# A change to a kernel

A Trainium2 kernel in Tile. Each change is traced through the code before it is run; then its result is given, and at the end why.

## The inputs

From the reference program:

~~~python
kernel_name = 'mk_adj_resnorm_d2_adj_512_b29884'
def setup_inputs(seed: int = 0):
    np.random.seed(seed)
    _w = jnp.asarray
    def _rec_inputs():
        import jax
        import jax.numpy as jnp
        _gk = jax.random.key(seed)
        x = -0.0005207 + 1.001 * jax.random.normal(jax.random.fold_in(_gk, 1), (4096, 512), jnp.float32)
        _a = jax.random.bernoulli(jax.random.fold_in(_gk, 2), 0.0078125, (4096, 4096))
        _af = _a.astype(jnp.float32)
        adj = _af
        return x, adj
    x, adj = _rec_inputs()
    def _L0_gnn_setup():
        import jax, jax.numpy as jnp
        import numpy as np
        N = 4096
        IN = 512
        D = 128
        H = 4
        SLOPE = 0.2
        NEG = -1e+30
        key = jax.random.key(seed)
        ks = jax.random.split(key, 8)
        stdv = 1.0 / np.sqrt(H * D)
        inputs = jax.random.normal(ks[0], (N, IN), jnp.float32)
        adjacency = jax.random.randint(ks[1], (N, N), 0, 2).astype(jnp.float32)
        weight = jax.random.uniform(ks[2], (IN, H * D), jnp.float32, -stdv, stdv)
        weight_u = jax.random.uniform(ks[3], (H, D, 1), jnp.float32, -1.0, 1.0)
        weight_v = jax.random.uniform(ks[4], (H, D, 1), jnp.float32, -1.0, 1.0)
        bias = jax.random.uniform(ks[5], (1, H * D), jnp.float32, -stdv, stdv)
        proj_w = jax.random.normal(ks[6], (IN, H * D), jnp.float32) * 0.02
        proj_b = jnp.zeros((H * D,), jnp.float32)
        return {'inputs': inputs, 'adjacency': adjacency, 'weight': weight, 'weight_u': weight_u, 'weight_v': weight_v, 'bias': bias, 'proj_w': proj_w, 'proj_b': proj_b}
    _L0_gnn_all = _L0_gnn_setup()
    _L0_gnn_in = {k: v for k, v in _L0_gnn_all.items() if k in ('weight', 'weight_u', 'weight_v', 'bias', 'proj_w', 'proj_b', )}
    del _L0_gnn_all
    def _L1_gnn_setup():
        import jax, jax.numpy as jnp
        import numpy as np
        N = 4096
        INPUT_DIM = 512
        KEY_DIM = 64
        OUT_DIM = 512
        N_HEADS = 8
        IDENTITY_BIAS = 0.01
        MASK_VAL = 1e+16
        def _xavier(key, shape, gain=np.sqrt(2.0)):
            std = gain * np.sqrt(2.0 / (shape[-2] + shape[-1]))
            return jax.random.normal(key, shape, dtype=jnp.float32) * np.float32(std)
        key = jax.random.key(seed)
        kx, ka, kk, kq, kv, ko = jax.random.split(key, 6)
        node_matrix = jax.random.normal(kx, (N, INPUT_DIM), dtype=jnp.float32)
        adjacency_matrix = jax.random.bernoulli(ka, 0.01, (N, N)).astype(jnp.float32)
        Wks = _xavier(kk, (N_HEADS, INPUT_DIM, KEY_DIM))
        Wqs = _xavier(kq, (N_HEADS, INPUT_DIM, KEY_DIM))
        Wvs = _xavier(kv, (N_HEADS, INPUT_DIM, KEY_DIM))
        Wo = _xavier(ko, (N_HEADS, KEY_DIM, OUT_DIM))
        return {'node_matrix': node_matrix, 'adjacency_matrix': adjacency_matrix, 'Wks': Wks, 'Wqs': Wqs, 'Wvs': Wvs, 'Wo': Wo}
    _L1_gnn_all = _L1_gnn_setup()
    _L1_gnn_in = {k: v for k, v in _L1_gnn_all.items() if k in ('Wks', 'Wqs', 'Wvs', 'Wo', )}
    del _L1_gnn_all
    return {
        "x": x,
        "adj": adj,
        "L0_gnn_weight": _L0_gnn_in["weight"],
        "L0_gnn_weight_u": _L0_gnn_in["weight_u"],
        "L0_gnn_weight_v": _L0_gnn_in["weight_v"],
        "L0_gnn_bias": _L0_gnn_in["bias"],
        "L0_gnn_proj_w": _L0_gnn_in["proj_w"],
        "L0_gnn_proj_b": _L0_gnn_in["proj_b"],
        "L1_gnn_Wks": _L1_gnn_in["Wks"],
        "L1_gnn_Wqs": _L1_gnn_in["Wqs"],
        "L1_gnn_Wvs": _L1_gnn_in["Wvs"],
        "L1_gnn_Wo": _L1_gnn_in["Wo"],
    }
~~~

## The kernel

This version passes the check below. Parts that the changes do not touch are left out, as marked.

~~~python
from contextlib import ExitStack
import concourse.bass as bass
import concourse.tile as tile
from concourse import mybir
from concourse.masks import make_identity
from concourse._compat import with_exitstack
F32 = mybir.dt.float32
BF16 = mybir.dt.bfloat16
I32 = mybir.dt.int32
F8 = mybir.dt.float8e4
AF = mybir.ActivationFunctionType
ALU = mybir.AluOpType
AX = mybir.AxisListType
DRAM = bass.MemoryType.DRAM
PSUM = bass.MemoryType.PSUM
P = 128
# ... lines 17 to 22 left out
F_MAX = 40.0
SUM_MIN = 1e-20
SUM_MAX = 1e30
class Later:
# ... lines 27 to 29 left out
    def at(self, steps, fn):
        self.todo.append((self.n + steps, fn))
    def step(self):
        self.n += 1
        due = [fn for n, fn in self.todo if n <= self.n]
        self.todo = [(n, fn) for n, fn in self.todo if n > self.n]
        for fn in due:
            fn()
# ... lines 38 to 57 left out
):
    nc = tc.nc
    N, D = x.shape
    H0, D0, _ = weight_u.shape
    H1, _, KD = wks.shape
    NT = N // P
    NG = NT // 4
    KC = D // P
    PW = 1024
    NP = N // PW
    BT = PW // P
    LA = 6
    HP = P // KD
    const = ctx.enter_context(tc.tile_pool(name="gconst", bufs=1))
    small = ctx.enter_context(tc.tile_pool(name="gsmall", bufs=3))
    dram = ctx.enter_context(tc.tile_pool(name="gdram", bufs=1, space=DRAM))
# ... lines 74 to 78 left out
    x1_d = [dram.tile([P, D], F32, name=f"x1_d{i}") for i in range(NT)]
# ... lines 80 to 103 left out
    def attention(heads, width, values, front, finish, ring, work, psum, copy_engine):
        pending = []
        state = {}
        def drain():
            if pending:
                pending.pop(0)()
        def products(i, h, c, k, pt):
            def go():
                o = state[i]["o"]
                for b in range(4):
                    j = c * BT + k * 4 + b
                    nc.tensor.matmul(o[:, h * width:(h + 1) * width], pt[:, b, :],
                                     values[:, j, h * width:(h + 1) * width],
                                     start=(j == 0), stop=(j == NT - 1))
                if h == heads - 1 and j == NT - 1:
                    s = state.pop(i)
                    finish(i, s["o"], s["nm"], s["sums"])
            return go
        def back(i, h, c):
            s = state[i]
            if h == 0 and c == 0:
                s["o"] = psum.tile([P, heads * width], F32, name="o_ps", bufs=1)
            z = s.pop((h, c))
            nc.scalar.activation(z, z, AF.Exp, bias=s["nm"][:, h:h + 1], scale=1.0,
                                 accum_out=s["sums"][:, h, c:c + 1])
            for k in range(BT // 4):
# ... lines 130 to 133 left out
                pt = work.tile([P, 4, P], F32, name="pt", bufs=3)
                if copy_engine(k) == "scalar":
                    nc.scalar.activation(pt, p, AF.Copy)
                else:
                    nc.vector.tensor_copy(pt, p)
                drain()
                pending.append(products(i, h, c, k, pt))
        steps = [(i, h, c) for i in range(NT) for h in range(heads) for c in range(NP)]
        for n in range(len(steps) + LA):
            if n < len(steps):
                i, h, c = steps[n]
                if h == 0 and c == 0:
                    state[i] = {
                        "nm": small.tile([P, heads], F32, name="nm"),
                        "sums": small.tile([P, heads, NP], F32, name="sums"),
                    }
                if c == 0:
                    mx = small.tile([P, NP], F32, name="mx")
# ... lines 152 to 154 left out
                if c == NP - 1:
                    nc.vector.tensor_reduce(state[i]["nm"][:, h:h + 1], mx, AX.X, ALU.max,
# ... lines 157 to 161 left out
    def one_over_sums(sums, heads):
        total = small.tile([P, heads], F32, name="total")
        nc.vector.tensor_reduce(total, sums, AX.X, ALU.add)
        rinv = small.tile([P, heads], F32, name="rinv")
        nc.vector.reciprocal(rinv, total)
        return rinv
    with tc.tile_pool(name="l0", bufs=1) as l0:
        support = l0.tile([P, NT, D], F32, name="support")
        f1_b = l0.tile([P, H0, N], F32, name="f1_b")
        f2 = l0.tile([P, NT, H0], F32, name="f2")
        with tc.tile_pool(name="l0s", bufs=2) as sp, \
                tc.tile_pool(name="l0sp", bufs=2, space=PSUM) as ps:
# ... lines 174 to 189 left out
            for g in range(NG):
                if g + 1 < NG:
                    load_x(g + 1)
                xg = xs.pop(g)
                xT = sp.tile([P, KC, 4 * P], F32, name="xT")
                transpose_group(xT, xg, ps, "t_ps")
                f1 = sp.tile([P, 4, H0], F32, name="f1")
                for t in range(4):
                    i = 4 * g + t
                    s_ps = ps.tile([P, D], F32, name="s_ps")
                    for c in range(KC):
                        nc.tensor.matmul(s_ps, xT[:, c, t * P:(t + 1) * P], w_sb[:, c, :],
                                         start=(c == 0), stop=(c == KC - 1))
                    b_ps = ps.tile([P, D], F32, name="b_ps")
# ... lines 204 to 206 left out
                    nc.scalar.activation(support[:, i, :], s_ps, AF.Copy)
                    for k, f in ((0, f1[:, t, :]), (1, f2[:, i, :])):
# ... lines 209 to 211 left out
                        nc.vector.tensor_reduce(f, prod, AX.X, ALU.add)
# ... lines 213 to 216 left out
                for h in range(H0):
                    p = ps.tile([P, 4, P], F32, name="f_ps")
# ... lines 219 to 221 left out
                    nc.scalar.activation(f1_b[:, h, g * 4 * P:(g + 1) * 4 * P],
                                         p.rearrange("p t r -> p (t r)"), AF.Copy)
        with tc.tile_pool(name="l0w", bufs=2) as wp, \
                tc.tile_pool(name="l0r", bufs=LA + 2) as ring, \
                tc.tile_pool(name="l0p", bufs=1, space=PSUM) as ps:
            adjs = {}
            bases = {}
            def load_adj(i, c):
                adjs[i, c] = wp.tile([P, PW], F32, name="adj_sb", bufs=NP + 1)
                nc.sync.dma_start(adjs[i, c], adj[i * P:(i + 1) * P, c * PW:(c + 1) * PW])
            def front0(i, h, c, z, m):
                if i == 0 and h == 0:
                    load_adj(0, c)
                if h == 1 and c == 0:
                    bases[i] = wp.tile([P, D], F32, name="y0")
# ... lines 237 to 242 left out
                pen = wp.tile([P, PW], F32, name="pen")
                nc.vector.tensor_scalar(pen, z, 0.0, NEG, op0=ALU.is_equal, op1=ALU.mult)
                nc.vector.tensor_tensor_reduce(z, z, pen, 1.0, LOWEST, ALU.add, ALU.max, m)
                if h == H0 - 1:
                    del adjs[i, c]
                    if i + 1 < NT:
                        load_adj(i + 1, c)
            def finish0(i, o, nm, sums):
# ... lines 251 to 253 left out
                agg = wp.tile([P, H0, D0], F32, name="agg", bufs=1)
                nc.vector.tensor_mul(agg, o.rearrange("p (h d) -> p h d", h=H0),
                                     rinv[:, :, None].to_broadcast([P, H0, D0]))
                y = bases.pop(i)
                nc.vector.tensor_add(y, y, agg.rearrange("p h d -> p (h d)"))
                layernorm(y, y)
                nc.sync.dma_start(x1_d[i], y)
            attention(H0, D0, support, front0, finish0, ring, wp, ps, lambda k: "scalar")
    with tc.tile_pool(name="l1", bufs=1) as l1:
        kT = l1.tile([P, KC, N], F32, name="kT")
        v = l1.tile([P, NT, D], F32, name="v")
        wo_sb = l1.tile([P, KC, D], F32, name="wo_sb")
        nc.scalar.dma_start(wo_sb, wo.rearrange("(c a) k e -> (a k) c e", a=HP))
        with tc.tile_pool(name="l1s", bufs=2) as sp, \
                tc.tile_pool(name="l1sp", bufs=2, space=PSUM) as ps:
            w3 = {}
            for name, src in (("wk", wks), ("wv", wvs), ("wq", wqs)):
                w3[name] = sp.tile([P, KC, H1, KD], F32, name=name, bufs=1)
# ... lines 272 to 276 left out
            def load_x1(g):
                x1s[g] = sp.tile([P, 4, D], F32, name="x1_sb")
                for t in range(4):
                    nc.sync.dma_start(x1s[g][:, t, :], x1_d[4 * g + t])
            load_x1(0)
            for g in range(NG):
                if g + 1 < NG:
                    load_x1(g + 1)
                xT = sp.tile([P, KC, 4 * P], F32, name="x1T", bufs=1)
                transpose_group(xT, x1s.pop(g), ps, "t_ps")
                qg = sp.tile([P, KC, 4 * P], F32, name="q_sb", bufs=1)
                for m in range(KC):
                    k_ps = ps.tile([P, 4 * P], F32, name="k_ps")
# ... lines 290 to 293 left out
                    q_ps = ps.tile([P, 4 * P], F32, name="q_ps")
# ... lines 295 to 297 left out
                    nc.scalar.activation(qg[:, m, :], q_ps, AF.Copy, scale=float(KD) ** -0.5)
                nc.sync.dma_start(q_d[g], qg.rearrange("p c (t r) -> p c t r", r=P))
                for t in range(4):
                    v_ps = ps.tile([P, D], F32, name="v_ps")
# ... lines 302 to 304 left out
                    nc.scalar.activation(v[:, 4 * g + t, :], v_ps, AF.Copy)
        with tc.tile_pool(name="l1w", bufs=2) as wp, \
                tc.tile_pool(name="l1r", bufs=LA + 2) as ring, \
                tc.tile_pool(name="l1p", bufs=1, space=PSUM) as ps:
            pens = {}
            qs = {}
            x1t = {}
            def load_q(i):
                qs[i] = wp.tile([P, KC, P], F32, name="qT")
                nc.sync.dma_start(qs[i], q_d[i // 4][:, :, i % 4, :])
            def load_pen(i, c):
                a = wp.tile([P, PW], F32, name="pen_sb", bufs=NP + 1)
# ... lines 317 to 321 left out
                nc.gpsimd.tensor_scalar(a, a, -1.0, MASK_VAL, op0=ALU.add, op1=ALU.mult)
                if diag:
                    nc.vector.scalar_tensor_tensor(a[:, d:d + P], ident, IDENTITY_BIAS,
                                                   a[:, d:d + P], op0=ALU.mult, op1=ALU.add)
                pens[i, c] = a
            def front1(i, h, c, z, m):
# ... lines 328 to 331 left out
                if h == 1 and c == 0:
                    x1t[i] = wp.tile([P, D], F32, name="y1")
                    nc.sync.dma_start(x1t[i], x1_d[i])
                    if i + 1 < NT:
                        load_q(i + 1)
                a = (h % HP) * KD
                s_ps = ps.tile([P, PW], F32, name="s_ps", bufs=2)
                for b in range(PW // 512):
                    j = c * PW + b * 512
                    nc.tensor.matmul(s_ps[:, b * 512:(b + 1) * 512], qs[i][a:a + KD, h // HP, :],
                                     kT[a:a + KD, h // HP, j:j + 512], start=True, stop=True)
                nc.vector.tensor_tensor_reduce(z, s_ps, pens[i, c], 1.0, LOWEST, ALU.add, ALU.max,
                                               m)
                if h == H1 - 1:
                    del pens[i, c]
                    if i + 1 < NT:
                        load_pen(i + 1, c)
            def finish1(i, o, nm, sums):
                rinv = one_over_sums(sums, H1)
                o_sb = wp.tile([P, H1, KD], F32, name="o_sb", bufs=1)
                nc.vector.tensor_mul(o_sb, o.rearrange("p (h d) -> p h d", h=H1),
                                     rinv[:, :, None].to_broadcast([P, H1, KD]))
                flat = o_sb.rearrange("p h d -> p (h d)")
                t_ps = ps.tile([P, KC, P], F32, name="m_ps")
                for c in range(KC):
                    nc.tensor.transpose(t_ps[:, c, :], flat[:, c * P:(c + 1) * P], ident)
                oT = wp.tile([P, KC, P], F32, name="oT", bufs=1)
                nc.vector.tensor_copy(oT, t_ps)
                y_ps = ps.tile([P, D], F32, name="m_ps")
                for c in range(KC):
                    nc.tensor.matmul(y_ps, oT[:, c, :], wo_sb[:, c, :],
                                     start=(c == 0), stop=(c == KC - 1))
                y = x1t.pop(i)
                nc.vector.tensor_add(y, y, y_ps)
                layernorm(y, y)
                nc.sync.dma_start(out[i * P:(i + 1) * P, :], y)
            attention(H1, KD, v, front1, finish1, ring, wp, ps,
# ... lines 369 to 386 left out
):
    nc = tc.nc
    N, D = x.shape
    H0, D0, _ = weight_u.shape
    H1, _, KD = wks.shape
    NT = N // P
    G = 512
    NG = N // G
    GT = G // P
    KC = D // P
    HP = P // KD
    NP1 = H1 // HP
    CH = 8
    NCH = NT // CH
# ... lines 401 to 405 left out
    NCJ = NT // CJ
    BK = 3
    MS = 64
    MA = 32
    ctx.enter_context(tc.manual_schedule())
    main = ctx.enter_context(ExitStack())
    const = main.enter_context(tc.tile_pool(name="const", bufs=1))
    small = main.enter_context(tc.tile_pool(name="small", bufs=6))
    dram = main.enter_context(tc.tile_pool(name="dram", bufs=1, space=DRAM))
    ident = const.tile([P, P], F32, name="ident")
    make_identity(nc, ident)
    minus_half = const.tile([P, 1], F32, name="minus_half")
    nc.gpsimd.memset(minus_half, -0.5)
    ones = const.tile([P, KD], F32, name="ones")
    nc.gpsimd.memset(ones, 1.0)
    ident_e = const.tile([P, P], F32, name="ident_e")
    nc.vector.tensor_scalar(ident_e, ident, 1.0100501670841679, None, op0=ALU.mult)
    most = const.tile([P, NG * NP1], F32, name="most")
    total = const.tile([P, NG * NP1], F32, name="total")
    base_d = [dram.tile([P, D], F32, name=f"base_d{i}") for i in range(NT)]
    x1_d = [dram.tile([P, D], F32, name=f"x1_d{i}") for i in range(NT)]
    sup_d = [dram.tile([P, NT, W0], F32, name=f"sup_d{h}") for h in range(H0)]
    fr_d = [dram.tile([2, H0, W], F32, name=f"fr_d{w}") for w in range(NW)]
    adj_d = [[dram.tile([W, CJ * P], BF16, name=f"adj_d{w}_{c}") for c in range(NCJ)]
             for w in range(NW)]
    x1T_d = [dram.tile([P, KC, G], F32, name=f"x1T_d{g}") for g in range(NG)]
    k_d = [[dram.tile([P, 2, G], F32, name=f"k_d{m}_{c}") for c in range(NCH)]
           for m in range(NP1)]
    v_d = [[dram.tile([P, CH, P], F32, name=f"v_d{m}_{c}") for c in range(NCH)]
           for m in range(NP1)]
    q_d = [[dram.tile([P, G], F32, name=f"q_d{m}_{g}") for g in range(NG)]
           for m in range(NP1)]
    def on_all_partitions(src, n):
        return bass.AP(tensor=src.tensor, offset=src.offset, ap=[[0, P], [1, n]])
    def normal_factors(y):
        st = small.tile([P, 6], F32, name="bn_st")
        nc.vector.bn_stats(st, y)
        mv = small.tile([P, 2], F32, name="bn_mv")
        nc.vector.bn_aggr(mv, st)
        ve = small.tile([P, 1], F32, name="bn_ve")
        nc.gpsimd.tensor_scalar(ve, mv[:, 1:2], EPS, None, op0=ALU.add)
        rs = small.tile([P, 1], F32, name="bn_rs")
        nc.gpsimd.tensor_tensor(rs, ve, minus_half, op=ALU.pow)
        nb = small.tile([P, 1], F32, name="bn_nb")
# ... lines 450 to 458 stand in the diff
    with tc.tile_pool(name="l0", bufs=NG) as l0, \
            tc.tile_pool(name="l0t", bufs=NCJ) as adjT_p, \
            tc.tile_pool(name="l0w", bufs=2) as wp, \
            tc.tile_pool(name="op", bufs=6, space=PSUM) as op:
        LA = 3
        fs, dj, sup, stage, adjT = {}, {}, {}, {}, {}
        fr_t, agg_t, az_t, o_t, p_t = {}, {}, {}, {}, {}
        pools = [(adjT_p, wp), None]
        passes = [(w, h) for w in range(NW) for h in range(H0)]
        steps = [(w, h, j) for w, h in passes for j in range(NT)]
        def narrow(w, c):
            if w:
                token = small.tile([P, 1], F32, name="token")
                nc.vector.memset(token, 0.0)
                seen = small.tile([P, 1], F32, name="seen")
                nc.gpsimd.tensor_copy(seen, token)
            nc.gpsimd.dma_start(adj_d[w][c],
                                adj[w * W:(w + 1) * W, c * CJ * P:(c + 1) * CJ * P])
        def turn_in0(w, c):
            stage[w, c] = adjT_p.tile([P, CJ, W], BF16, name="stage", bufs=2)
            nc.sync.dma_start_transpose(stage[w, c], adj_d[w][c])
        def shrink(w, c, k):
            if k == 0:
                adjT[w, c] = pools[w % 2][0].tile([P, CJ, W], F8, name="adjT", bufs=NCJ)
            nc.scalar.activation(adjT[w, c][:, k, :], stage[w, c][:, k, :], AF.Copy,
                                 saturate=False)
        def values(n, g):
            sup[n, g] = pools[n % 2][1].tile([P, GT, W0], F32, name="sup_t", bufs=NG)
            return sup[n, g]
        def load_fr(w, h):
            fr_t[w, h] = wp.tile([P, 2, W], F32, name="fr_t")
# ... lines 490 to 494 left out
        def front(w, h, j):
            fr = fr_t[w, h]
            if j % 2 == 0:
                z = wp.tile([P, 2, W], F8, name="z")
# ... lines 499 to 502 left out
                az = wp.tile([P, 2, W], F8, name="az")
                nc.vector.tensor_tensor(
                    az.bitcast(I32), adjT[w, j // CJ][:, j % CJ:j % CJ + 2, :].bitcast(I32),
                    z.bitcast(I32), op=ALU.bitwise_and)
                az_t[w, h, j // 2] = az
            p = wp.tile([P, W], F32, name="p", bufs=LA + 1)
# ... lines 509 to 512 left out
        with tc.tile_pool(name="l0s", bufs=2) as sp:
# ... lines 514 to 533 left out
            def factors(g, s4):
# ... lines 535 to 541 left out
                nc.scalar.activation(fr[:, 0], src, AF.Copy)
                nc.scalar.activation(fr[:, 1], src, AF.Exp, scale=1.0 - SLOPE)
                flat = fs[g].rearrange("p k t h -> p k (t h)")
                nc.vector.tensor_reduce(span[:, g, 0:2], flat, AX.X, ALU.max)
                nc.vector.tensor_reduce(span[:, g, 2:4], flat, AX.X, ALU.min)
# ... lines 547 to 555 left out
                def rest():
                    p = op.tile([P, G], F32, name="o_ps")[0:2 * H0 * GT, 0:P]
# ... lines 558 to 560 left out
                    r0 = g * G % W
                    nc.sync.dma_start(
                        fr_d[g * G // W][:, :, r0:r0 + G].rearrange(
                            "k h (t r) -> (k h) t r", r=P), row)
                later.at(3, rest)
            beside = {}
            for c in range(NCJ):
                beside.setdefault(3 * c + 1, []).append(lambda c=c: narrow(0, c))
                beside.setdefault(3 * c + 6, []).append(lambda c=c: turn_in0(0, c))
                beside.setdefault(3 * c + 8, []).append(lambda c=c: [shrink(0, c, k) for k in (0, 1)])
                beside.setdefault(3 * c + 9, []).append(lambda c=c: [shrink(0, c, k) for k in (2, 3)])
            beside.setdefault(NT // 2, []).append(lambda: load_fr(0, 0))
            beside.setdefault(NT - 2, []).append(lambda: [front(*u) for u in steps[0:LA]])
            xTs = {}
            def turn_x(g, c):
                if c == 0:
                    xTs[g] = sp.tile([P, KC, G], F32, name="xT")
# ... lines 578 to 583 left out
                else:
                    nc.scalar.activation(dst, p.rearrange("p t r -> p (t r)"), AF.Copy)
            for c in range(KC):
                turn_x(0, c)
            for g in range(NG):
                xg = [xs[g * GT + t] for t in range(GT)]
                xT = xTs.pop(g)
                if g == 0:
                    nc.gpsimd.tensor_add(bb[:, 0, :], bb[:, 0, :], bb[:, 1, :])
                for t in range(GT):
                    nc.gpsimd.tensor_tensor(xg[t], xg[t], bb[:, 0, :], op=ALU.add)
                fs[g] = l0.tile([P, 2, GT, H0], F32, name="f")
                s4 = sp.tile([P, GT, H0, W0], F32, name="s4")
                for t in range(GT):
                    i = g * GT + t
                    if t == 1 and g + 2 < NG:
# ... lines 600 to 602 left out
                    s_ps = op.tile([P, G], F32, name="o_ps")
                    for c in range(KC):
                        nc.tensor.matmul(s_ps, xT[:, c, t * P:(t + 1) * P], w_sb[c],
                                         start=(c == 0), stop=(c == KC - 1))
                    if g + 1 < NG and t == GT - 1:
                        turn_x(g + 1, t)
                    b_ps = op.tile([P, G], F32, name="o_ps")
# ... lines 610 to 612 left out
                    if g + 1 < NG and t < GT - 1:
                        turn_x(g + 1, t)
                    nc.scalar.activation(s4[:, t, :, 0:D0],
                                         s_ps.rearrange("p (h d) -> p h d", h=H0), AF.Copy)
                    for k in range(2):
# ... lines 618 to 621 left out
                        nc.vector.tensor_reduce(fs[g][:, k, t, :], prod, AX.X, ALU.add)
                    base = sp.tile([P, D], F32, name="base", bufs=4)
                    nc.vector.tensor_tensor(base, b_ps, xg[t], op=ALU.add)
                    nc.sync.dma_start(base_d[i], base)
                    later.step()
                factors(g, s4)
            later.flush()
        turn_p = right.enter_context(wait_by_tile("turn", 2, side="right"))
        wk = turn_p.tile([P, KC, H1, KD], F32, name="wk", bufs=1)
# ... lines 631 to 633 left out
        def load_xT(g):
            xTs[g] = turn_p.tile([P, KC, G], F32, name="xT1")
            nc.sync.dma_start(xTs[g], x1T_d[g])
        with wait_by_tile("l0v", 2) as vp:
            pools[1] = vp, vp
            def beside_unit(w, h, j):
                n = w * H0 + h
                if j == 2 * LA and n + 1 < len(passes):
                    w1, h1 = passes[n + 1]
                    load_fr(w1, h1)
                    for g in range(NG):
                        nc.sync.dma_start(values(n + 1, g), sup_d[h1][:, g * GT:(g + 1) * GT, :])
                u = h * NT + j
# ... lines 647 to 655 left out
                elif u % 4 == 0 and NT <= u < NT + 4 * KC:
                    load_w(wk, wks, (u - NT) // 4)
                elif h == H0 - 1 and j in (NT // 2, NT // 2 + CJ):
                    load_xT((j - NT // 2) // CJ)
            def finish(w, h, o):
# ... lines 661 to 663 left out
                def invert(k):
                    width = min(BK, WT - k * BK)
                    den = small.tile([P, BK], F32, name="den")
                    nc.vector.tensor_scalar(den[:, 0:width], o[k][:, 0:width, D0], 1e-30, None,
                                            op0=ALU.max)
                    rinv[k] = small.tile([P, BK], F32, name="rinv")
                    nc.vector.reciprocal(rinv[k][:, 0:width], den[:, 0:width])
                def divide(t):
                    k, b = t // BK, t % BK
                    nc.scalar.activation(agg_t[w][:, t, h, :], o[k][:, b, 0:D0], AF.Copy,
                                         scale=rinv[k][:, b:b + 1])
                for k in range(len(o)):
                    later.at(2, lambda k=k: invert(k))
                for t in range(WT):
                    later.at(4 + t, lambda t=t: divide(t))
                    if h == H0 - 1:
                        later.at(5 + t, lambda t=t: add_base(w, t))
                        later.at(12 + 3 * t // 2, lambda t=t: close(w, t))
            def add_base(w, t):
                nc.gpsimd.dma_start(agg_t[w][:, t].rearrange("p h d -> p (h d)"),
                                    base_d[w * WT + t], accum_op=ALU.add)
            def close(w, t):
# ... lines 686 to 688 left out
                def normalise():
                    nc.scalar.activation(y, y, AF.Identity, bias=nb, scale=rs)
                    nc.sync.dma_start(x1_d[i], y)
                later.at(6, normalise)
                later.at(8 if w + 1 < NW else 11, lambda: turn(y, i))
            def turn(y, i):
# ... lines 695 to 697 left out
                later.at(2, lambda: turned(p, i))
            def turned(p, i):
                x1T = turn_p.tile([P, KC, P], F32, name="x1T", bufs=4)
                nc.scalar.activation(x1T, p, AF.Copy)
                nc.sync.dma_start(x1T_d[i // GT][:, :, i % GT * P:(i % GT + 1) * P], x1T)
            for n, (w, h, j) in enumerate(steps):
                if n + LA < len(steps):
                    beside_unit(*steps[n + LA])
                    front(*steps[n + LA])
                if j == 0:
                    o_t[w, h] = [op.tile([P, G], F32, name="o_ps")[:, 0:BK * W0].rearrange(
                        "p (b d) -> p b d", b=BK) for _ in range((WT + BK - 1) // BK)]
                o = o_t[w, h]
                p = p_t.pop((w, h, j))
                s = sup[w * H0 + h, j // GT][:, j % GT, :]
                for t in range(WT):
                    nc.tensor.matmul(o[t // BK][:, t % BK, :], p[:, t * P:(t + 1) * P], s,
                                     start=(j == 0 and t % BK == 0), stop=(j == NT - 1),
                                     skip_group_check=True)
                if j == NT - 1:
                    finish(w, h, o_t.pop((w, h)))
                later.step()
            for _ in range(4 + WT):
                later.step()
    with wait_by_tile("l1", 1) as l1, wait_by_tile("l1a", 2) as lp, \
# ... lines 723 to 729 stand in the diff
        def load_adjT(g, c):
            at[g, c] = lp.tile([P, CH, G], BF16, name="adjT1", bufs=NCH + 2)
            for n in range(0, CH, CJ):
                turn_in(at[g, c][:, n:n + CJ, :], g, c * CH + n)
# ... lines 734 to 740 stand in the diff
                d = mdt[g][:, t, t * P:(t + 1) * P]
                nc.vector.tensor_tensor(d, d, ident_e, op=ALU.max)
        def load_kv(g, m, c):
            kt[g, m, c] = lp.tile([P, 2 * G], F32, name="k_sb", bufs=3)
            nc.sync.dma_start(kt[g, m, c], k_d[m][c].rearrange("p a r -> p (a r)"))
            vt[g, m, c] = lp.tile([P, CH, P], F32, name="v_sb", bufs=3)
            nc.sync.dma_start(vt[g, m, c], v_d[m][c])
        def load_q(g, m):
            qt[g, m] = lp.tile([P, G], F32, name="q_sb")
            nc.sync.dma_start(qt[g, m], q_d[m][g])
        def score(g, m, j):
            s = ps.tile([P, HP, G], F32, name="s_ps")
            a = j % CH * P
            k = kt[g, m, j // CH]
            for c in range(0, P, MS):
                for e in range(HP):
                    r = slice(e * KD, (e + 1) * KD)
                    nc.tensor.matmul(s[c:c + MS, e, :], k[r, a + c:a + c + MS],
                                     qt[g, m][r, :], start=True, stop=True)
            return s
        first = {}
        with wait_by_tile("l1s", 2) as sp:
            wq = sp.tile([P, KC, H1, KD], F32, name="wq", bufs=1)
            wv = sp.tile([P, KC, H1, KD], F32, name="wv", bufs=1)
# ... lines 765 to 768 left out
            def keys_or_queries(g, w, dst):
                for m in range(0, NP1, 2):
                    s = ps.tile([P, HP, G], F32, name="s_ps")
# ... lines 772 to 775 left out
                    kq = sp.tile([P, HP, G], F32, name="kq")
                    if w is wk:
                        nc.vector.tensor_copy(kq, s)
                    else:
                        nc.scalar.activation(kq, s, AF.Copy, scale=float(KD) ** -0.5)
                    for n in range(2):
                        nc.sync.dma_start(dst[m + n][g // 2][:, g % 2, :] if w is wk
                                          else dst[m + n][g], kq[:, n, :])
                    later.step()
                    later.step()
            def all_values(g):
                vg = sp.tile([P, GT, D], F32, name="vg")
                for t in range(0, GT, 2):
                    at_end = g == NG - 1 and t == GT - 2
                    if at_end:
                        for n in range(3):
                            first[n] = score(0, 0, n)
                            nc.scalar.activation(first[n], first[n], AF.Exp)
                        v2 = [xp.tile([P, GT, P], F32, name="x_ps").rearrange("p t r -> p (t r)")
                              for _ in range(2)]
                    else:
                        v2 = ps.tile([P, HP, G], F32, name="s_ps")
# ... lines 798 to 802 left out
                    nc.scalar.activation(vg[:, t, :], v2[0], AF.Copy)
                    if at_end:
                        nc.scalar.activation(vg[:, t + 1, :], v2[1], AF.Copy)
                    else:
                        nc.vector.tensor_copy(vg[:, t + 1, :], v2[1])
                    later.step()
                    later.step()
                for m in range(NP1):
# ... lines 811 to 814 left out
            for g in range(NG):
                if g and g + 1 < NG:
                    load_xT(g + 1)
                if g == NG - 3:
# ... lines 819 to 822 left out
                if g == NG - 2:
                    for c in range(1, NCH):
                        load_adjT(0, c)
                if g == NG - 1:
                    finish_md(0)
                if g > 1:
                    keys_or_queries(g, wk, k_d)
                keys_or_queries(g, wq, q_d)
                all_values(g)
                xTs.pop(g)
            later.flush()
        right.close()
        with wait_by_tile("l1w", 2) as wp, wait_by_tile("l1o", 1, space=PSUM) as op:
            NB = 3
            later = Later()
            pairs = [(g, m) for g in range(NG) for m in range(NP1)]
            units = [(g, m, j) for g, m in pairs for j in range(NT)]
            index = {u: n for n, u in enumerate(units)}
            def loads(u):
                n = index[u]
                g, m, j = u
                if j % CH == 0:
                    if n + CH < len(units):
                        g1, m1, j1 = units[n + CH]
                        if j1 == 0:
                            load_q(g1, m1)
# ... lines 849 to 923 stand in the diff
                def rest():
                    nc.scalar.activation(den, r, AF.Copy, accum_out=most[:, n:n + 1])
                    nc.gpsimd.tensor_tensor(on_t[g][:, m, :], o_sb.pop((g, m)), r, op=ALU.mult)
                for t in range(GT):
                    later.at(1 + t, lambda t=t: invert(t))
# ... lines 929 to 951 stand in the diff
                    nc.scalar.activation(y, y, AF.Identity, bias=nb, scale=rs)
                    nc.sync.dma_start(out[i * P:(i + 1) * P, :], y)
                later.at(wait, normalise)
            per_pair = [list(range(j, min(j + NB, NT))) for j in range(0, NT, NB)]
            n_short = 6
# ... lines 957 to 969 stand in the diff
                    weigh(*u, su)
                if extra_tile:
                    close1(*extra_tile, extra[:, 1, :], wait)
                if extra_sum:
                    divide(*extra_sum, extra[:, 0, :])
                for u in batch:
                    add_up(*u)
                for g, m, j in last:
                    products(g, m, j)
# ... lines 979 to 985 stand in the diff
                for js in per_pair if n + 1 < len(pairs) else last_pair:
                    whole = len(js) == NB
# ... lines 988 to 1031 stand in the diff
                       wvs, wo, out)
_INS = ['x', 'adj', 'L0_gnn_weight', 'L0_gnn_weight_u', 'L0_gnn_weight_v', 'L0_gnn_bias',
        'L0_gnn_proj_w', 'L0_gnn_proj_b', 'L1_gnn_Wks', 'L1_gnn_Wqs', 'L1_gnn_Wvs', 'L1_gnn_Wo']
_OUTS = [((4096, 512), 'float32')]
def kernel(**inputs):
    import numpy as _np
    import concourse.bacc as _bacc
    import concourse.tile as _tile
    from concourse import mybir as _mybir
    from concourse.bass_utils import run_bass_kernel_spmd as _run
    nc = _bacc.Bacc("TRN2", target_bir_lowering=False, num_devices=1)
    arrays, args = {}, []
    for name in _INS:
        a = _np.ascontiguousarray(inputs[name])
        arrays[f"in_{name}_dram"] = a
        args.append(nc.dram_tensor(f"in_{name}_dram", a.shape, _mybir.dt.from_np(a.dtype), kind="ExternalInput").ap())
    for i, (shape, dtype) in enumerate(_OUTS):
        dt = _mybir.dt.from_np(_np.dtype(dtype))
        args.append(nc.dram_tensor(f"out_{i}_dram", shape, dt, kind="ExternalOutput").ap())
    with _tile.TileContext(nc) as tc:
        tile_gat_then_masked_attention(tc, *args)
    r = _run(nc, [arrays], core_ids=[0])
    got = tuple(r.results[0][f"out_{i}_dram"] for i in range(len(_OUTS)))
    return got[0]
~~~

## The check

Each version is built for the chip and then run in the instruction-level simulator with its race detector on. The run must end, and the outputs must be finite and agree with the reference within bounds. A version can fail by a data race, a semaphore race, a deadlock, NaN or inf, wrong values, a read of memory that it has not written, or a refusal by the build. The simulator fills memory that was never written with NaN and refuses most reads of bytes that still belong to an earlier tile. Tile gives a tile its slot at its first write; tiles of one tag take their slots in the order in which the code first writes them, while other ready work may be reordered; a deadlock over slots is found when the kernel is built. The race detector takes semaphore waits and drains, with what follows from them, as order. Queue order serves between TensorE's matmuls and transposes, except in the row-tile case below; on another engine it does not order a compute instruction's write after an earlier compute instruction's read, whatever the distance. It also counts as data races, when nothing orders them, two engines on one PSUM bank and 32-partition quadrant, reads included; two matmuls from different row tiles of one tiling mode into one bank and quadrant; and two Pool instructions in which different Q7 cores both read or both write the same 16 partitions, the cores being counted from each operand's start partition. A wait on an engine's compute instruction covers its earlier compute instructions. Most reads of SBUF or PSUM bytes last written under another tensor's name are refused, padding included.

## Change 1, to the kernel above

~~~diff
--- before.py
+++ after.py
@@ -450,9 +450,27 @@
         nc.gpsimd.tensor_tensor(nb, mv[:, 0:1], rs, op=ALU.mult)
         nc.gpsimd.tensor_scalar(nb, nb, -1.0, None, op0=ALU.mult)
         return rs, nb
+    def count_ok(count):
+        ok = small.tile([P, 8], F32, name="ok")
+        ends = small.tile([P, 6], F32, name="ends")
+        for n, op in ((0, ALU.max), (2, ALU.min)):
+            nc.vector.tensor_reduce(ends[:, 2 + n:4 + n],
+                                    span[:, :, n:n + 2].rearrange("p g k -> p k g"), AX.X, op)
+        nc.vector.tensor_reduce(ends[:, 0:1], total, AX.X, ALU.add)
+        nc.vector.tensor_reduce(ends[:, 1:2], most, AX.X, ALU.add)
+        for n, (value, limit, op) in enumerate((
+                (ends[:, 2:3], F_MAX, ALU.is_le), (ends[:, 3:4], F_MAX, ALU.is_le),
+                (ends[:, 4:5], -F_MAX, ALU.is_ge), (ends[:, 5:6], -F_MAX, ALU.is_ge),
+                (ends[:, 0:1], SUM_MAX, ALU.is_le), (ends[:, 1:2], 1.0 / SUM_MIN, ALU.is_le))):
+            nc.vector.tensor_scalar(ok[:, n:n + 1], value, limit, None, op0=op)
+        all_ok = small.tile([P, 1], F32, name="all_ok")
+        nc.vector.tensor_reduce(all_ok, ok[:, 0:6], AX.X, ALU.min)
+        nc.tensor.matmul(count, all_ok, ones[:, 0:1], start=True, stop=True)
+        nc.vector.tensor_copy(counted, count)
     def wait_by_tile(name, bufs, **kw):
         return tc.tile_pool(name=name, bufs=bufs, reuse_waits="tile", **kw)
     span = const.tile([P, NG, 4], F32, name="span")
+    counted = const.tile([1, 1], I32, name="counted")
     right = main.enter_context(ExitStack())
     xp = right.enter_context(tc.tile_pool(name="xp", bufs=2, space=PSUM, side="right"))
     later = Later()
@@ -723,7 +741,7 @@
             wait_by_tile("l1p", 3, space=PSUM) as ps:
         wo_sb = l1.tile([P, KC, D], F32, name="wo_sb")
         nc.scalar.dma_start(wo_sb, wo.rearrange("(c a) k e -> (a k) c e", a=HP))
-        kt, vt, qt, at, mdt, pt, q_sum, o_t, o_sb, a_sum, on_t = ({} for _ in range(11))
+        kt, vt, qt, at, mdt, pt, pw, q_sum, o_t, o_sb, on_t = ({} for _ in range(11))
         def turn_in(dst, g, j0):
             r = g * G % W
             nc.sync.dma_start_transpose(dst, adj_d[g * G // W][j0 // CJ][r:r + G, :])
@@ -734,7 +752,7 @@
         def load_md(g):
             mdb = lp.tile([P, GT, G], BF16, name="mdb", bufs=1)
             turn_in(mdb, g, g * GT)
-            mdt[g] = lp.tile([P, GT, G], F32, name="md")
+            mdt[g] = lp.tile([P, GT, G], F32, name="md", bufs=1)
             nc.gpsimd.dma_start(mdt[g], mdb)
         def finish_md(g):
             for t in range(GT):
@@ -849,75 +867,78 @@
                         load_kv(g1, m1, j1 // CH)
                     if m == NP1 - 1 and g + 1 < NG:
                         load_adjT(g + 1, j // CH)
-                if m == 1 and j == 0 and g + 1 < NG:
+                if m == NP1 - 1 and j == min(g * GT + 7, NT - 2) and g + 1 < NG:
                     load_md(g + 1)
-                if m == 2 and j == 0 and g + 1 < NG:
-                    finish_md(g + 1)
+                if m == 0 and g and j == (g - 1) * GT:
+                    finish_md(g)
             def scores(g, m, j):
                 loads((g, m, j))
                 return first[index[g, m, j]] if index[g, m, j] in first else score(g, m, j)
-            def both_heads(j):
-                return j % 2 == 0 and j % 16 != 14
             def weigh(g, m, j, s):
                 if index[g, m, j] not in first:
                     nc.scalar.activation(s, s, AF.Exp)
-                p = wp.tile([P, HP, G], F32, name="p1", bufs=10)
+                p = wp.tile([P, HP, G], F32, name="p1", bufs=16)
                 if j // GT == g:
                     mask = mdt[g][:, j % GT, None, :]
                 else:
                     mask = at[g, j // CH][:, j % CH, None, :]
                 nc.vector.tensor_tensor(p, s, mask.to_broadcast([P, HP, G]), op=ALU.mult)
-                pt[g, m, j] = p
+                pt[g, m, j] = pw[g, m, j] = p
+            def kind(g, m, i):
+                if i == 0:
+                    return None
+                if i % 4 == 3 or (g, m) == pairs[-1] and i >= NT // 2 - 4:
+                    return nc.vector
+                return nc.gpsimd
             def add_up(g, m, j):
-                if j < 2:
+                if j % 2 == 0:
                     return
-                p = pt[g, m, j]
-                if j == 2:
+                a, b = pt.pop((g, m, j - 1)), pt.pop((g, m, j))
+                who = kind(g, m, j // 2)
+                def first():
                     q_sum[g, m] = wp.tile([P, HP, G], F32, name="q_sum")
+                    nc.gpsimd.tensor_tensor(q_sum[g, m], a, b, op=ALU.add)
+                def join():
+                    if who is nc.vector:
+                        nc.vector.tensor_tensor(a, a, b, op=ALU.add)
+                    else:
+                        nc.gpsimd.dma_start(a, b, accum_op=ALU.add)
+                def add():
                     q = q_sum[g, m]
-                    nc.gpsimd.tensor_tensor(q, pt[g, m, 0], p, op=ALU.add)
-                    nc.gpsimd.tensor_tensor(q[:, 1, :], q[:, 1, :], pt[g, m, 1][:, 1, :],
-                                            op=ALU.add)
+                    nc.gpsimd.tensor_tensor(q, q, a, op=ALU.add)
+                if who is None:
+                    later.at(1, first)
                     return
-                q = q_sum[g, m]
-                if both_heads(j):
-                    nc.gpsimd.tensor_tensor(q, q, p, op=ALU.add)
-                    return
-                nc.gpsimd.tensor_tensor(q[:, 1, :], q[:, 1, :], p[:, 1, :], op=ALU.add)
-                if j == 3:
-                    a_sum[g, m] = op.tile([P, G], F32, name="a_ps")
-                    nc.vector.tensor_tensor(a_sum[g, m], pt[g, m, 1][:, 0, :], p[:, 0, :],
-                                            op=ALU.add)
+                later.at(2, join)
+                if (g, m, j) == units[-1]:
+                    last_sum.append(a)
                 else:
-                    a = a_sum[g, m]
-                    nc.vector.tensor_tensor(a, a, p[:, 0, :], op=ALU.add)
-                if j == NT - 1:
-                    part = wp.tile([P, G], F32, name="a_sb")
-                    nc.scalar.activation(part, a_sum.pop((g, m)), AF.Copy)
-                    later.at(5, lambda: nc.vector.tensor_tensor(q[:, 0, :], q[:, 0, :], part,
-                                                                op=ALU.add))
+                    later.at(3 if who is nc.vector else 4, add)
+            last_sum = []
             def products(g, m, j):
                 if j == 0:
-                    o_t[g, m] = op.tile([P, G], F32, name="o1_ps")
+                    o_t[g, m] = op.tile([P, 2, G], F32, name="o1_ps")
                 o = o_t[g, m]
-                p = pt[g, m, j]
+                p = pw.pop((g, m, j))
                 v = vt[g, m, j // CH]
-                for c in range(0, P, MA):
-                    r = slice(c, c + MA)
-                    nc.tensor.matmul(o[r, :], v[:, j % CH, r], p[:, c // KD, :],
-                                     start=(j == 0), stop=(j == NT - 1))
-            def all_sums(g, m, s):
-                q = q_sum.pop((g, m))
-                for c in range(0, P, MA):
-                    nc.tensor.matmul(s[c:c + MA, :], ones[:, 0:MA], q[:, c // KD, :],
-                                     start=True, stop=True)
+                for n in range(2):
+                    r = slice(n * MS, (n + 1) * MS)
+                    for e in range(HP):
+                        c = slice(e * KD, (e + 1) * KD)
+                        nc.tensor.matmul(o[c, n, :], v[r, j % CH, c], p[r, e, :],
+                                         start=(j == 0), stop=(j == NT - 1))
+            def all_sums(qs, s):
+                for n, q in enumerate(qs):
+                    for c in range(0, P, MA):
+                        nc.tensor.matmul(s[c:c + MA, :], ones[:, 0:MA], q[:, c // KD, :],
+                                         start=(n == 0), stop=(n == len(qs) - 1))
             def divide(g, m, s):
                 if m == 0:
                     on_t[g] = wp.tile([P, NP1, G], F32, name="on")
                 n = index[g, m, 0] // NT
-                den = wp.tile([P, G], F32, name="den1")
+                den = wp.tile([P, G], F32, name="den1", bufs=1)
                 nc.scalar.activation(den, s, AF.Copy, accum_out=total[:, n:n + 1])
-                r = wp.tile([P, G], F32, name="r1")
+                r = wp.tile([P, G], F32, name="r1", bufs=1)
                 def invert(t):
                     a = slice(t * P, (t + 1) * P)
                     nc.vector.reciprocal(r[:, a], den[:, a])
@@ -929,23 +950,25 @@
                 later.at(GT + 2, rest)
             def divide_at_once(g, m, s):
                 n = index[g, m, 0] // NT
-                r = wp.tile([P, G], F32, name="r1")
+                r = wp.tile([P, G], F32, name="r1", bufs=1)
                 o = o_sb.pop((g, m))
                 for t in range(GT):
                     a = slice(t * P, (t + 1) * P)
                     nc.vector.reciprocal(r[:, a], s[:, a])
                     nc.vector.tensor_tensor(on_t[g][:, m, a], o[:, a], r[:, a], op=ALU.mult)
                 for src, sums in ((s, total), (r, most)):
-                    den = wp.tile([P, G], F32, name="den1")
+                    den = wp.tile([P, G], F32, name="den1", bufs=1)
                     nc.scalar.activation(den, src, AF.Copy, accum_out=sums[:, n:n + 1])
             def project(g, t, s, ms=range(NP1)):
                 for m in ms:
                     nc.tensor.matmul(s, on_t[g][:, m, t * P:(t + 1) * P], wo_sb[:, m, :],
                                      start=(m == 0), stop=(m == NP1 - 1))
-            def close1(g, t, s, wait=6):
+            def load_y(g, t):
+                y_t[g, t] = wp.tile([P, D], F32, name="y1", bufs=5)
+                nc.sync.dma_start(y_t[g, t], x1_d[g * GT + t])
+            def close1(g, t, s, wait=4):
                 i = g * GT + t
-                y = wp.tile([P, D], F32, name="y1", bufs=4)
-                nc.sync.dma_start(y, x1_d[i])
+                y = y_t.pop((g, t))
                 nc.vector.tensor_tensor(y, y, s, op=ALU.add)
                 rs, nb = normal_factors(y)
                 def normalise():
@@ -957,13 +980,15 @@
             ends = [NB * n - (n > n_short) for n in range(len(per_pair) + 1)]
             last_pair = [list(range(a, b)) for a, b in zip(ends, ends[1:])]
             tiles = [(g, t) for g in range(NG) for t in range(GT)]
-            last = []
-            def step(batch, extra_sum, extra_tile, wait=6):
+            last, y_t = [], {}
+            def step(batch, extra_sum, extra_tile, wait=4):
                 got = [scores(*u) for u in batch]
+                if extra_tile and extra_tile not in y_t:
+                    load_y(*extra_tile)
                 if extra_sum or extra_tile:
                     extra = ps.tile([P, HP, G], F32, name="s_ps")
                 if extra_sum:
-                    all_sums(*extra_sum, extra[:, 0, :])
+                    all_sums([q_sum.pop(extra_sum)], extra[:, 0, :])
                 if extra_tile:
                     project(*extra_tile, extra[:, 1, :])
                 for u, su in zip(batch, got):
@@ -979,7 +1004,9 @@
                 for g, m, j in last:
                     if j == NT - 1:
                         o_sb[g, m] = wp.tile([P, G], F32, name="o_sb")
-                        nc.scalar.activation(o_sb[g, m], o_t.pop((g, m)), AF.Copy)
+                        o = o_t.pop((g, m))
+                        nc.scalar.activation(o_sb[g, m], o[:, 0, :], AF.Copy)
+                        nc.vector.tensor_tensor(o_sb[g, m], o_sb[g, m], o[:, 1, :], op=ALU.add)
                 last[:] = batch
                 later.step()
             for n, (g, m) in enumerate(pairs):
@@ -988,44 +1015,29 @@
                     step([(g, m, j) for j in js],
                          None if whole or n < 1 else pairs[n - 1],
                          None if whole or n < NP1 + 1 else tiles[n - NP1 - 1])
+            for t in tiles[-5:]:
+                load_y(*t)
             step([], None, None)
-            for _ in range(3):
+            later.step()
+            step([], None, tiles[-5], 2)
+            y_ps = ps.tile([P, HP, G], F32, name="s_ps")
+            den_ps = ps.tile([P, HP, G], F32, name="s_ps")
+            o_ps = op.tile([P, 2, G], F32, name="o1_ps")
+            y_ps = [y_ps[:, 0, :], y_ps[:, 1, :], o_ps[:, 0, :], o_ps[:, 1, :]]
+            project(*tiles[-4], y_ps[0], range(NP1 - 1))
+            all_sums([q_sum.pop(pairs[-1]), last_sum[0]], den_ps[:, 0, :])
+            for n in range(1, GT):
+                project(*tiles[n - GT], y_ps[n], range(NP1 - 1))
+            divide_at_once(*pairs[-1], den_ps[:, 0, :])
+            for n in range(GT):
+                project(*tiles[n - GT], y_ps[n], [NP1 - 1])
+            for n in range(GT):
+                close1(*tiles[n - GT], y_ps[n], 1)
+                if n == 0:
+                    count_ok(den_ps[0:1, 1, 0:1])
                 later.step()
-            step([], None, tiles[-5], 2)
-            den_ps = ps.tile([P, HP, G], F32, name="s_ps")[:, 0, :]
-            all_sums(*pairs[-1], den_ps)
-            y_ps = [op.tile([P, G], F32, name=name) for name in ("o1_ps", "a_ps")]
-            for n in range(2):
-                project(*tiles[n - 4], y_ps[n], range(NP1 - 1))
-            divide_at_once(*pairs[-1], den_ps)
-            for n in range(2):
-                project(*tiles[n - 4], y_ps[n], [NP1 - 1])
-                close1(*tiles[n - 4], y_ps[n], 2)
-                later.step()
-            for t in tiles[-2:]:
-                step([], None, t, 2)
             later.flush()
-    with tc.tile_pool(name="fin", bufs=1) as fin, \
-            tc.tile_pool(name="finp", bufs=1, space=PSUM) as ps:
-        ok = fin.tile([P, 8], F32, name="ok")
-        ends = fin.tile([P, 6], F32, name="ends")
-        for n, op in ((0, ALU.max), (2, ALU.min)):
-            nc.vector.tensor_reduce(ends[:, 2 + n:4 + n],
-                                    span[:, :, n:n + 2].rearrange("p g k -> p k g"), AX.X, op)
-        nc.vector.tensor_reduce(ends[:, 0:1], total, AX.X, ALU.add)
-        nc.vector.tensor_reduce(ends[:, 1:2], most, AX.X, ALU.add)
-        for n, (value, limit, op) in enumerate((
-                (ends[:, 2:3], F_MAX, ALU.is_le), (ends[:, 3:4], F_MAX, ALU.is_le),
-                (ends[:, 4:5], -F_MAX, ALU.is_ge), (ends[:, 5:6], -F_MAX, ALU.is_ge),
-                (ends[:, 0:1], SUM_MAX, ALU.is_le), (ends[:, 1:2], 1.0 / SUM_MIN, ALU.is_le))):
-            nc.vector.tensor_scalar(ok[:, n:n + 1], value, limit, None, op0=op)
-        all_ok = fin.tile([P, 1], F32, name="all_ok")
-        nc.vector.tensor_reduce(all_ok, ok[:, 0:6], AX.X, ALU.min)
-        count = ps.tile([1, 1], F32, name="count")
-        nc.tensor.matmul(count, all_ok, ones[:, 0:1], start=True, stop=True)
-        count_i = fin.tile([1, 1], I32, name="count_i")
-        nc.vector.tensor_copy(count_i, count)
-        number = nc.values_load(count_i[0:1, 0:1], min_val=0, max_val=P)
+    number = nc.values_load(counted[0:1, 0:1], min_val=0, max_val=P)
     main.close()
     with tc.If(number < P):
         general_layers(tc, x, adj, weight, weight_u, weight_v, bias, proj_w, proj_b, wks, wqs,
~~~

### Trace

1. Hunks in order.
- H1: `count_ok` moves the final range test into a function; `ok`, `ends`, `all_ok` come from `small`; new `counted` [1,1] I32 in `const`.
- H2: dict `a_sum` replaced by `pw`.
- H3: tag `md` goes to `bufs=1`.
- H4: `load_md`/`finish_md` move; `p1` goes from 10 to 16 slots; `add_up` joins pairs of `p1` tiles in place (DVE add or accumulating GpSimd DMA) through `later`; `a_ps` is gone; `o1_ps` becomes [P,2,G]; `products` contracts over 64-row halves; `all_sums` takes a list; `den1`, `r1` get one slot.
- H5: `r1`, `den1` one slot in `divide_at_once`; `load_y` split off, `y1` 5 slots, `wait=4`.
- H6: `step` calls `load_y`.
- H7: `o_sb` is the sum of both halves of `o`.
- H8: new tail; pools `fin`, `finp` removed; `values_load` reads `counted`.

Constants: NT=32, G=512, NG=8, GT=4, KD=64, HP=2, NP1=4, MS=64, MA=32, NB=3, CH=8. `per_pair` is ten batches of 3 and [30,31], 11 steps per pair.

2. PSUM space and `products`. `l1p`: 3 × [P,2,512] fp32 = 6 banks. `l1o`: before `o1_ps` + `a_ps` = 2 banks, now one 2-bank tile. Total 8. Do the two row tiles meet in one bank? `o[c, n, :]` with `r = slice(n * MS, ...)`: rows 0–63 write bank 0, rows 64–127 bank 1, so each row tile has its own bank. Inside a bank, e=0 writes partitions 0–63 and e=1 partitions 64–127, different quadrants, so each `start=(j == 0)` clears only its own bits. `v[r, ...]` and `p[r, e, :]` share their start partition. H7 adds the halves: ScalarE reads bank 0, DVE reads bank 1 with one PSUM input. The sum is the full 128-row contraction.

3. `md` with one slot. `weigh` reads `mdt[g]` at j//4 == g. For g=0, m=3 the last read is j=3 and `load_md(1)` is at j=min(7,30)=7. For g=6 the reads are j=24..27 and the load is at min(31,30)=30, in a later batch than [27,28,29]. `finish_md(g)` runs at m=0, j=(g−1)·4; for g=7 that is j=24, before the first use at j=28. For g=1 it is j=0, after the load in the previous pair. Every load follows the last read in code order, so the slot can be handed on.

4. The in-place join against `products`. Does `join` alter `a` before TensorE has read it? `products` runs on `last`, one step after `weigh`. With `add_up` at step s and `later.n` = s, `later.at(2, join)` fires at the `later.step()` ending step s+1, after that step's `products`. For j=3: `a` (j=2) is weighed in step 0 and multiplied in step 1; `b` is weighed in step 1 and multiplied in step 2; `join` comes at the end of step 2. For j=5 both tiles are in step 1 and multiplied in step 2, again ahead of `join`. The matmul read precedes the write in code order, and Tile tracks it on the tile. `first` at +1 only reads `a`, `b`. The accumulating DMA is issued from `nc.gpsimd`, the engine that the Trainium skill, DMA: Bandwidth & Descriptors, names for accumulation; both sides are fp32 and each destination element is named once.

5. Is `q_sum` complete when summed? The last batch [30,31] of pair n−1 is step s. i=15 gives 15%4==3, so DVE: `join` at end of s+1, `add` (+3) at end of s+2. i=14 (j=29, step s−1, DMA): `add` (+4) at end of s+2. `q_sum.pop(extra_sum)` occurs in the non-whole step of pair n, s+11. `first` for j=1 fires at the end of step 0, ahead of the first `add` (j=3, step 1, end of step 4). All 16 pairs i=0..15 are added once.

6. `p1` slots. A tile `a` lives until `add`. For j=3, `a` is tile 2, freed at end of step 4; by then tiles 0..14 are written. Tile 18, sixteen later, is written in step 6. For j=5, tile 4 is freed at end of step 4, and tile 20 is written in step 6. For j=7, tile 6 is freed at end of step 5, and tile 22 comes in step 7. For j=9 (`a`=8, step 3), freed at end of step 6, tile 24 comes in step 8. Sixteen slots cover it.

SBUF per partition: `p1` +6×4 KiB = +24; `md` −8; `den1` −2; `r1` −2; `a_sb` −4; `y1` +2; the small tiles of `count_ok` and `counted` aside, net +10 KiB. The total is not formed here.

7. `den1`, `r1`, `y1`. `divide` writes `den`; `rest` at +6 is the last user of `den` and `r`; the next `divide` is 11 steps on. In the loop one `y1` lives about 4 steps of 11.

8. Last pair. `ends` = 0,3,…,18,20,23,26,29,32: the short batch [18,19] is the seventh, and [29,30,31] is step S. n=31 gives `tiles[26]`, so `tiles[-5:]` = 27..31 remain. `normalise` of tile 26 fires within 4 steps, before the five `load_y`, which fill exactly 5 slots. `rest` of pair 30 is set at step S−4 with +6, firing at the end of call S+1. Joins for i≥12 are on DVE. j=29 and j=31 are added up at S: joins at end of `step([], None, None)`, after `products` of 29..31; `add` for j=29 (+3) fires at the lone `later.step()`. j=31 goes to `last_sum`. i=11 (j=23, DVE) and i=10 (j=21, DMA, step S−3, add at end of S) are finished too. `all_sums([q_sum, last_sum[0]])` accumulates two matmuls per quadrant, with `start=(n == 0)` on four separate quadrants.

9. Tail PSUM. `extra` for tile 27, `y_ps`, `den_ps` take the three `s_ps` slots. `o_ps` takes the `o1_ps` slot, whose previous tile was evacuated in `step([], None, None)`. The four `y_ps[n]` are four distinct banks. `project(..., range(3))` opens with `start=(m == 0)` and `[NP1 - 1]` closes with `stop`; no other start touches those banks between. `on_t[7][:, 0:3]` is written by then (pair 30 at S+1), and m=3 by `divide_at_once`. That function has DVE and ScalarE reading the same `den_ps` bank; the loop is unchanged, and the order comes from Tile serialising two engines on one bank within a tensor.

10. `count_ok`. The target `den_ps[0:1, 1, 0:1]` is bank 1 of `den_ps`, unused otherwise, with `start=True`. lhsT `all_ok` [128,1], rhs `ones[:, 0:1]`, output [1,1]. `total` and `most` have 32 columns: 0..30 from `divide`/`rest`, 31 from `divide_at_once`, all earlier in code order. `span` is written in layer 0. `counted` is written by `tensor_copy` before `values_load`. The removed `fin` pool carried only slot-reuse waits; the data dependences remain on the tiles. The loop variable `op` is local to the function and leaves the pool untouched. `counted` lies in `const`, and the load precedes `main.close()`.

11. Weighing. No fault follows from the printed lines. The open risks, in order: the SBUF total after about +10 KiB, which is not summed here; a builder limit on the SBUF-to-SBUF accumulating DMA, where the `md` cast DMA and the layer-0 `accum_op` show only related forms; and the two row tiles in `products`. The riskiest new access is the in-place write of `a` in `join`, closed by `later.at(2, join)`, which places it after `products` reads the tile; the row tiles are closed by `o[c, n, :]`. The forecast is a pass.

Verdict before the run: it passes the check (chance of passing: 66 in 100).

### Result

The version passed the check. It also gave the right result on a Trainium2 chip.

## Why change 1 passed

A near version deadlocked:

~~~text
DeadlockException: Deadlock detected!
Tile y1_25390 (needed by I-25391, InstDMACopy from kernel.py::968) is waiting for a slot of tag 'y1' (without tag= or offset=, a tile's tag is its name) of pool 'l1w' (bufs=5); all of that tag's slots are held by y1_25178, y1_25382, y1_25384, y1_25386, y1_25388.
If the tiles on a line above must be live at the same time, raise bufs= for their tag or give some of them another tag.
  line 1063, in kernel: with _tile.TileContext(nc) as tc:
~~~

From that version to this one:

~~~diff
--- before.py
+++ after.py
@@ -967,5 +967,5 @@
                 y_t[g, t] = wp.tile([P, D], F32, name="y1", bufs=5)
                 nc.sync.dma_start(y_t[g, t], x1_d[g * GT + t])
-            def close1(g, t, s, wait=6):
+            def close1(g, t, s, wait=4):
                 i = g * GT + t
                 y = y_t.pop((g, t))
@@ -982,5 +982,5 @@
             tiles = [(g, t) for g in range(NG) for t in range(GT)]
             last, y_t = [], {}
-            def step(batch, extra_sum, extra_tile, wait=6):
+            def step(batch, extra_sum, extra_tile, wait=4):
                 got = [scores(*u) for u in batch]
                 if extra_tile and extra_tile not in y_t:
~~~

The tightest place is the tail, where `for t in tiles[-5:]: load_y(*t)` takes all five `y1` slots (`bufs=5`) for tiles 27 to 31. Tile 26's `y1` must be released first, and its last users are in `normalise`, set by `later.at(wait, normalise)`.

In the last pair `ends` puts the short batch [18,19] seventh of eleven. That step closes `tiles[26]`, and five `later.step()` calls follow up to the end of the loop (steps 7 to 11). With `wait=4`, `normalise` fires at the end of step 10, ahead of the five loads.

With `wait=6` it fires only in `step([], None, None)`, after the loads. The message shows this: y1_25390 waits while y1_25178 (by count tile 26, the only earlier `y1` whose `normalise` has not yet fired) and four fresh tiles hold the slots. The rule comes from the message: five slots cannot hold six live tiles. The loop closes through the code: the fifth load and tile 26's store, `nc.sync.dma_start(out[...], y)`, share the `nc.sync` queue under `tc.manual_schedule()`, so the store that frees the slot likely stands behind the waiting load. The build found the deadlock, so no program resulted.

The kernel before the change also had `wait=6`, but loaded `y1` inside `close1`, one tile at a time. By count `wait=5` would also fire in time; not run.

The trace in hindsight. Step 8 decided it: "`normalise` of tile 26 fires within 4 steps, before the five `load_y`, which fill exactly 5 slots". Step 6 is false in one count: j=7 has i=3, so `kind` gives `nc.vector`, `add` is set with +3 in step 2, and tile 6 is freed at the end of step 4, not step 5; the sixteen slots cover it either way. The distance of 11 steps in steps 5 and 7 does not hold for the last pair, whose short batch comes 7 steps after the previous one; `add` and `rest` have fired by then as well. Steps 4, 5 and 8 relied on the order of `Later`, whose constructor and `flush` are left out; step 10's claim that `span` is written in layer 0 rests on the two `tensor_reduce` lines printed in `factors`. The result settles the doubts of step 11: the added SBUF fits, the builder accepts the SBUF-to-SBUF accumulating DMA in `join`, and the two row tiles in `products` raise no bank race, each having its own bank.

To carry over. When a change hoists loads so that they fill every slot of a tag at once, count the deferred steps until the previous tile's last user is written, and check that it comes before the last load in code order, above all when its store shares the load's queue.
